# A change to a kernel

A Trainium2 kernel in raw Bass. Each change is traced through the code before it is run; then its result is given, and at the end why.

## The inputs

From the reference program:

~~~python
kernel_name = 'mk_seq_postln_d4_jaxref_r8_2ce64b'
~~~

The reference program's inputs, by name, type and shape:

~~~text
L0_attn_query: float32 [1, 2048, 128]
L0_attn_Wq: float32 [128, 128]
L0_attn_bq: float32 [128]
L0_attn_Wk: float32 [128, 128]
L0_attn_bk: float32 [128]
L0_attn_Wv: float32 [128, 128]
L0_attn_bv: float32 [128]
L0_attn_Wo: float32 [128, 128]
L0_attn_bo: float32 [128]
L0_ffn_router_w: float32 [8, 128]
L0_ffn_router_b: float32 [8]
L0_ffn_w1: float32 [8, 1024, 128]
L0_ffn_b1: float32 [8, 1024]
L0_ffn_w2: float32 [8, 128, 512]
L0_ffn_b2: float32 [8, 128]
L1_attn_Wq: float32 [128, 128]
L1_attn_bq: float32 [128]
L1_attn_Wk: float32 [128, 128]
L1_attn_bk: float32 [128]
L1_attn_Wv: float32 [128, 128]
L1_attn_bv: float32 [128]
L1_attn_Wo: float32 [128, 128]
L1_attn_bo: float32 [128]
L1_attn_decay_param: float32 []
L1_ffn_w1_w: float32 [512, 128]
L1_ffn_w1_s: float32 [512]
L1_ffn_w2_w: float32 [512, 128]
L1_ffn_w2_s: float32 [512]
L1_ffn_h1_w: float32 [512, 512]
L1_ffn_h1_s: float32 [512]
L1_ffn_h2_w: float32 [512, 512]
L1_ffn_h2_s: float32 [512]
L1_ffn_w3_w: float32 [128, 512]
L1_ffn_w3_s: float32 [128]
L2_attn_W_in: float32 [128, 256]
L2_attn_conv_x_w: float32 [4, 1, 128]
L2_attn_conv_x_b: float32 [128]
L2_attn_conv_z_w: float32 [4, 1, 128]
L2_attn_conv_z_b: float32 [128]
L2_attn_W_xdbl: float32 [128, 96]
L2_attn_W_dt: float32 [64, 128]
L2_attn_inv_dt: float32 [128]
L2_attn_D: float32 [128]
L2_attn_W_out: float32 [256, 128]
L2_attn_b_out: float32 [128]
L2_ffn_wqkv: float32 [2, 128, 1536]
L2_ffn_q_scale: float32 [2, 64]
L2_ffn_k_scale: float32 [2, 64]
L2_ffn_wo: float32 [2, 512, 128]
L2_ffn_ln_g: float32 [2, 128]
L2_ffn_ln_b: float32 [2, 128]
L2_ffn_w1: float32 [2, 128, 682]
L2_ffn_b1: float32 [2, 682]
L2_ffn_w2: float32 [2, 341, 128]
L2_ffn_b2: float32 [2, 128]
L3_attn_scaling: float32 [64]
L3_attn_qkv_w: float32 [1536, 128]
L3_attn_qkv_b: float32 [1536]
L3_attn_o_w: float32 [128, 1024]
L3_attn_o_b: float32 [128]
L3_ffn_w1_w: float32 [512, 128]
L3_ffn_w1_s: float32 [512]
L3_ffn_w2_w: float32 [512, 128]
L3_ffn_w2_s: float32 [512]
L3_ffn_h1_w: float32 [512, 512]
L3_ffn_h1_s: float32 [512]
L3_ffn_h2_w: float32 [512, 512]
L3_ffn_h2_s: float32 [512]
L3_ffn_w3_w: float32 [128, 512]
L3_ffn_w3_s: float32 [128]
~~~

## The kernel

This version passes the check below. Parts that the changes do not touch are left out, as marked.

~~~python
from contextlib import ExitStack
import numpy as np
import concourse.bass as bass
from concourse import mybir
F32 = mybir.dt.float32
BF16 = mybir.dt.bfloat16
F16 = mybir.dt.float16
I32 = mybir.dt.int32
U32 = mybir.dt.uint32
ALU = mybir.AluOpType
ACT = mybir.ActivationFunctionType
AX = mybir.AxisListType
T, P, NT, NB = 2048, 128, 16, 4
HID2 = 341
BLK3 = [(0, 128), (128, 128), (256, 85)]
SPEC = [
    ("ident", 128), ("bmask", 128), ("hmask", 16), ("sin", 16), ("cos", 16), ("ones", 128),
    ("b0", 384), ("bo0", 128), ("rb", 8), ("iota8", 8), ("mb1", 64), ("mb2", 128),
    ("l1bq", 1), ("l1bk", 1), ("l1bkv", 256), ("l1bo", 128), ("decay", 1), ("expn", 128), ("tri", 128),
    ("trow", 128), ("scol", 1),
    ("f1s1", 4), ("f1s2", 4), ("f1h1", 4), ("f1h2", 4), ("f1s3", 128),
    ("cxw", 4), ("czw", 4), ("cxb", 1), ("czb", 1), ("invdt", 1), ("Dp", 1), ("bout", 128), ("acol", 16),
# ... lines 23 to 26 left out
OFF, NC = {}, 0
# ... lines 28 to 30 left out
BSPEC = [("identb", 128), ("maskS", 192), ("selB", 2048), ("selC", 2048), ("selm", 1024)]
BOFF, NBC = {}, 0
# ... lines 33 to 35 left out
class Eng:
    def __init__(self, sem):
        self.sem, self.n, self.ops, self.seen = sem, 0, [], {}
    def wait(self, *after):
        for t in after:
            if t is None:
                continue
            if isinstance(t, list):
                self.wait(*t)
                continue
            sem, v = t
            if self.seen.get(id(sem), 0) < v:
                self.seen[id(sem)] = v
                self.ops.append(lambda e, s=sem, n=v: e.wait_ge(s, n))
    def run(self, fn, *after):
        self.wait(*after)
        self.ops.append(fn)
    def do(self, fn, *after):
        self.wait(*after)
        self.n += 1
        self.ops.append(lambda e: fn(e).then_inc(self.sem, 1))
        return (self.sem, self.n)
    @property
    def last(self):
        return (self.sem, self.n)
class Ring:
    def __init__(self, bufs):
        self.bufs, self.free, self.i = bufs, [[] for _ in bufs], 0
    def take(self):
        k = self.i % len(self.bufs)
        self.i += 1
        return k, self.bufs[k], self.free[k]
    def release(self, k, *tokens):
        self.free[k] = list(tokens)
def program(nc, A, out, upto=8):
    ctx = ExitStack()
    with ctx:
        def sb(name, shape, dt=F32):
            return ctx.enter_context(nc.sbuf_tensor(name, shape, dt))
        X = sb("X", [P, NT, P])
        XT = sb("XT", [P, T + 1])
        CB = sb("CB", [P, NC])
        CBB = sb("CBB", [P, NBC], BF16)
# ... lines 79 to 81 left out
        NWK = 21700
        WK = sb("WK", [P, NWK])
        WO2 = sb("WO2", [P, 256])
        XB = sb("XB", [P, 4, P])
        ST = sb("ST", [P, 4, 4, 6])
        MV = sb("MV", [P, 4, 4, 2])
        NR = sb("NR", [P, 3, 256])
        SX = sb("SX", [P, 32])
        PS = ctx.enter_context(nc.psum_tensor("PS", [P, 8, 512], F32))
        eye = CB[:, OFF["ident"][0]:OFF["ident"][0] + 128]
        def c(name, a=0, b=None, p0=0, p1=P):
            o, w = OFF[name]
            return CB[p0:p1, o + a:o + (w if b is None else b)]
        def cb(name, a=0, b=None, p0=0, p1=P):
            o, w = BOFF[name]
            return CBB[p0:p1, o + a:o + (w if b is None else b)]
        def wk(off, n):
            assert off + n <= NWK, (off, n)
            return WK[:, off:off + n]
        def sem(name):
            return ctx.enter_context(nc.semaphore(name))
        pe, act, dve, pool, sp = (Eng(sem(f"s_{n}")) for n in ("pe", "act", "dve", "pool", "sp"))
        engines = [pe, act, dve, pool, sp]
        def mm(o, l, r, start, stop, *after, sig=False, skip=False):
            f = lambda e: e.matmul(o, l, r, start=start, stop=stop, skip_group_check=skip)
            return pe.do(f, *after) if sig else pe.run(f, *after)
        def tr(o, i, *after, sig=False):
            f = lambda e: e.transpose(o, i, eye)
            return pe.do(f, *after) if sig else pe.run(f, *after)
        def av(o, i, func, *after, bias=0.0, scale=1.0):
            return act.do(lambda e: e.activation(o, i, func, bias=bias, scale=scale), *after)
        def tt(eng, o, a, b, op, *after):
            return eng.do(lambda e: e.tensor_tensor(o, a, b, op), *after)
        def ts(eng, o, a, s1, s2, op0, op1, *after):
            if op1 is None:
                return eng.do(lambda e: e.tensor_scalar(o, a, s1, None, op0), *after)
            return eng.do(lambda e: e.tensor_scalar(o, a, s1, s2, op0, op1), *after)
        def stt(o, a, s, b, op0, op1, *after):
            return dve.do(lambda e: e.scalar_tensor_tensor(out=o, in0=a, scalar=s, in1=b, op0=op0, op1=op1), *after)
        def cp(eng, o, i, *after):
            return eng.do(lambda e: e.tensor_copy(o, i), *after)
        def red(o, i, op, *after, negate=None):
            return dve.do(lambda e: e.tensor_reduce(o, i, AX.X, op, negate=negate), *after)
        def ms(eng, o, v, *after):
            return eng.do(lambda e: e.memset(o, v), *after)
        def rcp(o, i, *after):
            return dve.do(lambda e: e.reciprocal(o, i), *after)
        def load(dst, src, *after):
            s = sem(f"s_ld{load.n}")
            load.n += 1
            sp.run(lambda e: e.dma_start(dst, src).then_inc(s, 16), *after)
            return (s, 16)
        load.n = 0
        def barrier():
            ends = [e.last for e in (pe, act, dve, pool) if e.n]
            for e in (pe, act, dve, pool):
                e.wait(ends)
            return ends
        def rsqrt(o, v, n, slot, *after):
            a, b = NR[:, 0, slot:slot + n], NR[:, 1, slot:slot + n]
            t = dve.do(lambda e: e.tensor_single_scalar(a.bitcast(I32), v.bitcast(I32), 1, ALU.logical_shift_right), *after)
            t = ts(dve, o.bitcast(I32), a.bitcast(I32), -1.0, 1597463007.0, ALU.mult, ALU.add, t)
            for _ in range(3):
                t = tt(dve, a, o, o, ALU.mult, t)
                t = stt(b, a, -0.5, v, ALU.mult, ALU.mult, t)
                t = stt(o, b, 1.5, o, ALU.add, ALU.mult, t)
            return t
        def bank(b, n=512, p0=0, p1=P):
            return PS[p0:p1, b, 0:n]
        x_keep = nc.dram_tensor("x_keep", (P, T), F32, kind="Internal").ap()
# ... lines 152 to 166 left out
        def transpose_x(banks, shifted=False):
            if not shifted and "xt" in state:
                return state.pop("xt")
            rows = state.pop("rows", None)
            ring = Ring(banks)
            done = []
            for b in range(NB):
                k, bk, free = ring.take()
                for j in range(4):
                    t = tr(PS[:, bk, j * 128:(j + 1) * 128], X[:, 4 * b + j, :], d_cb, rows[b] if rows else state["x"], free, sig=(j == 3))
                if not shifted:
                    if b % 2:
                        u = av(XT[:, b * 512:(b + 1) * 512], bank(bk), ACT.Copy, t)
                    else:
                        u = cp(dve, XT[:, b * 512:(b + 1) * 512], bank(bk), t)
                    done.append(u)
                    ring.release(k, u)
                else:
                    u = cp(dve, XT[0:64, b * 512:(b + 1) * 512], bank(bk, p1=64), t)
                    v = av(XT[64:128, b * 512 + 1:(b + 1) * 512 + 1], bank(bk, p0=64), ACT.Copy, t)
                    done.append([u, v])
                    ring.release(k, u, v)
            return done
        def ln_stats(slot, y, tok):
            for j in range(4):
                s = dve.do(lambda e, j=j: e.bn_stats(ST[:, slot, j, :], y[:, j, :]), tok)
            for j in range(4):
                a = dve.do(lambda e, j=j: e.bn_aggr(MV[:, slot, j, :], ST[:, slot, j, :]), s)
            return a
        def ln_scale(slot, n, tok):
            var = NR[:, 2, slot * 4:slot * 4 + 4 * n]
            rs = NR[:, 2, 16 + slot * 4:16 + slot * 4 + 4 * n]
            s = ts(dve, var.rearrange("p (s j) -> p s j", j=4), MV[:, slot:slot + n, :, 1], 1e-5, None, ALU.add, None, tok)
            return rs, rsqrt(rs, var, 4 * n, slot * 4, s)
        def add_bias(row, *after):
            state["x"] = tt(pool, X[:, :, :], X[:, :, :], row.unsqueeze(1).broadcast_to([P, NT, P]), ALU.add, state["x"], pool.last, *after)
        def ln_block(b, src, src_tok, n):
            xs = X[:, 4 * b:4 * b + 4, :]
            t0 = tt(dve, xs, src, xs, ALU.add, src_tok, state["x"])
            a = ln_stats(b, xs, t0)
            if (b + 1) % n:
                return t0
            b0 = b + 1 - n
            rs, s = ln_scale(b0, n, a)
            off = NR[:, 2, 32 + 4 * b0:32 + 4 * b0 + 4 * n]
            o = stt(off.rearrange("p (s j) -> p s j", j=4), MV[:, b0:b0 + n, :, 0], -1.0, rs.rearrange("p (s j) -> p s j", j=4), ALU.mult, ALU.mult, s)
            rows = state.setdefault("rows", [None] * NB)
            for i in range(4 * n):
                t, r = 4 * b0 + i, rs[:, i:i + 1]
                if i % 2:
                    v = av(X[:, t, :], X[:, t, :], ACT.Identity, o, scale=r, bias=off[:, i:i + 1])
                else:
                    u = ts(dve, X[:, t, :], X[:, t, :], MV[:, t // 4, t % 4, 0:1], r, ALU.subtract, ALU.mult, s)
                if i % 4 == 3:
                    rows[t // 4] = [u, v]
            if b == NB - 1:
                state["x"] = [tok for r in rows for tok in r]
            return t0
        def l0_attn():
            wqkv, wo = W2[:, 0:384], W2[:, 384:512]
            Q, K, V = wk(0, 2048).rearrange("p (t f) -> p t f", t=NT), wk(2048, 2048).rearrange("p (t f) -> p t f", t=NT), wk(4096, NT * 129).rearrange("p (t f) -> p t f", t=NT)
            o = 4096 + NT * 129
            TMP = [wk(o + i * 512, 512) for i in range(2)]
# ... lines 230 to 232 left out
            R = wk(o, 576).rearrange("p (s f) -> p s f", s=4)
            o += 576
            QT, CQT = wk(o, 2048), wk(o + 2048, 2048)
            o += 4096
            NUM = [wk(o + i * 288, 288) for i in range(3)]
            o += 864
            AO = wk(o, 2048).rearrange("p (t f) -> p t f", t=NT)
            o += 2048
            SM = [wk(o + i * 64, 64) for i in range(2)]
            o += 128
            AT = QT
            xt = transpose_x([0, 1])
            one = ms(pool, V[:, :, 128], 1.0)
            add_bias(c("bo0"), xt)
            ring = Ring([2, 3])
            tmp, k4r = Ring(TMP), Ring(K4)
            kvd = None
            qd = []
            mid = {}
            proj = {}
            def project(t):
                k, bk, free = ring.take()
                proj[t] = (k, bk, mm(bank(bk, 384), XT[:, t * 128:(t + 1) * 128], wqkv, True, True, d_w2, xt[t // 4], free, sig=True))
            def first(t):
                k, bk, m = proj.pop(t)
                kt, tb, tfree = tmp.take()
                qk = tb[:, 0:256]
                a = tt(dve, qk, PS[:, bk, 0:256], c("b0", 0, 256), ALU.add, m, tfree)
                v = tt(dve, V[:, t, 0:128], PS[:, bk, 256:384], c("b0", 256, 384), ALU.add, m)
                ring.release(k, v, a)
                g = qk.rearrange("p (g d) -> p g d", d=8)
                sm = SM[t % 2]
                a = red(sm[:, 0:32], g, ALU.max, a)
                a = tt(dve, g, g, sm[:, 0:32].unsqueeze(2).broadcast_to([P, 32, 8]), ALU.subtract, a)
                mid[t] = (kt, g, av(qk, qk, ACT.Exp, a), v)
            def second(t):
                kt, g, a, v = mid.pop(t)
                sm = SM[t % 2]
                a = red(sm[:, 32:64], g, ALU.add, a)
                a = rcp(sm[:, 32:64], sm[:, 32:64], a)
                r = sm[:, 32:64].unsqueeze(2).broadcast_to([P, 32, 8])
                k_ = tt(dve, K[:, t, :].rearrange("p (g d) -> p g d", d=8), g[:, 16:32, :], r[:, 16:32, :], ALU.mult, a)
                q_ = tt(dve, Q[:, t, :].rearrange("p (g d) -> p g d", d=8), g[:, 0:16, :], r[:, 0:16, :], ALU.mult, a)
                tmp.release(kt, q_)
                qd.append(q_)
                kk, kb, kfree = k4r.take()
                sn, cs = c("sin", t, t + 1), c("cos", t, t + 1)
                ts(dve, kb[:, 0, :], K[:, t, :], sn, None, ALU.mult, None, k_, kfree)
                ts(dve, kb[:, 1, :], K[:, t, :], cs, None, ALU.mult, None, k_)
                a = ts(dve, K[:, t, :], K[:, t, :], -1.0, 1.0, ALU.mult, ALU.add, dve.last)
                ts(dve, kb[:, 2, :], K[:, t, :], sn, None, ALU.mult, None, a)
                a = ts(dve, kb[:, 3, :], K[:, t, :], cs, None, ALU.mult, None, a)
                for s in range(4):
                    m = mm(bank(4 + s, 129), kb[:, s, :], V[:, t, 0:129], t == 0, t == NT - 1, a, v, one, sig=(s == 3))
                k4r.release(kk, m)
                return m
            project(0)
            for t in range(NT + 1):
                if t + 1 < NT:
                    project(t + 1)
                if t < NT:
                    first(t)
                if t:
                    m = second(t - 1)
            kvd = m
            rd = []
            for s in range(4):
                tt(dve, R[:, s, 0:128], PS[:, 4 + s, 0:128], c("bmask"), ALU.mult, kvd)
                rd.append(ts(dve, R[:, s, 128:144], c("hmask"), PS[:, 4 + s, 128:129], None, ALU.mult, None, kvd))
            ring = Ring([0, 1])
            qt = []
            for b in range(NB):
                k, bk, free = ring.take()
                for j in range(4):
                    m = tr(PS[:, bk, j * 128:(j + 1) * 128], Q[:, 4 * b + j, :], qd[4 * b + j], free, xt if b < 2 else None, sig=(j == 3))
                s_ = slice(b * 512, (b + 1) * 512)
                u = av(QT[:, s_], bank(bk), ACT.Copy, m)
                w = ts(dve, CQT[:, s_], QT[:, s_], -1.0, 1.0, ALU.mult, ALU.add, u)
                ring.release(k, u)
                qt.append([u, w])
            ring = Ring([2, 3, 4, 5])
            nr = Ring(NUM)
            aod = []
            num = {}
            def numer(t):
                s_ = slice(t * 128, (t + 1) * 128)
                toks = []
                for br, src in enumerate((QT, CQT)):
                    k, bk, free = ring.take()
                    m = mm(bank(bk, 288), src[:, s_], R[:, 2 * br:2 * br + 2, :], True, True, rd, qt[t // 4], free, sig=True)
                    toks.append((k, bk, m))
                kn, nb, nfree = nr.take()
                N = [nb[:, 0:144], nb[:, 144:288]]
                pieces = [ts(dve, N[i], PS[:, bk, 0:144], c("sin", t, t + 1), None, ALU.mult, None, m, nfree) for i, (k, bk, m) in enumerate(toks)]
                for i, (k, bk, m) in enumerate(toks):
                    pieces[i] = stt(N[i], PS[:, bk, 144:288], c("cos", t, t + 1), N[i], ALU.mult, ALU.add, pieces[i])
                    ring.release(k, pieces[i])
                num[t] = (kn, nb, pieces)
            def quotient(t):
                kn, nb, pieces = num.pop(t)
                n2 = nb.rearrange("p (b f) -> p b f", b=2)
                den = n2[:, :, 128:144]
                a = ts(dve, den, den, 1e-6, None, ALU.max, None, pieces)
                a = rcp(den, den, a)
                nv = n2[:, :, 0:128].rearrange("p b (h d) -> p b h d", d=8)
                a = tt(dve, nv, nv, den.unsqueeze(3).broadcast_to([P, 2, 16, 8]), ALU.mult, a)
                a = tt(pool, AO[:, t, :], nb[:, 0:128], nb[:, 144:272], ALU.add, a)
                nr.release(kn, a)
                aod.append(a)
            for t in range(NT + 1):
                if t < NT:
                    numer(t)
                if t:
                    quotient(t - 1)
            ring = Ring([0, 1])
            last_q = pe.last
            ev = []
            for b in range(NB):
                k, bk, free = ring.take()
                for j in range(4):
                    m = tr(PS[:, bk, j * 128:(j + 1) * 128], AO[:, 4 * b + j, :], aod[4 * b + j], qt, free, sig=(j == 3))
                u = av(AT[:, b * 512:(b + 1) * 512], bank(bk), ACT.Copy, m, last_q)
                ring.release(k, u)
                ev.append(u)
            ring = Ring([6, 7])
            for b in range(NB):
                k, bk, free = ring.take()
# ... lines 360 to 363 left out
        def l0_ffn():
            XH, XL = wk(0, 1024).bitcast(F16), wk(1024, 1024).bitcast(F16)
            WH = [wk(2048 + e * 1536, 768).bitcast(F16) for e in range(8)]
            WL = [wk(2816 + e * 1536, 768).bitcast(F16) for e in range(8)]
            G3 = wk(14336, 1024).bitcast(BF16)
            GS = [wk(15360 + i * 512, 512) for i in range(2)]
            S1 = [wk(16384 + i * 512, 512) for i in range(3)]
            HF = [wk(17920 + i * 512, 512) for i in range(3)]
            HP = [wk(19456 + i * 512, 512).bitcast(F16).rearrange("p (s n) -> p s n", s=2) for i in range(4)]
            o = [19456]
            def small(n, w=8):
                o[0] += n
                return wk(o[0] - n, n).rearrange("p (t e) -> p t e", e=w)
            G, L, M8, IX, IF, O1, RG = (small(128) for _ in range(7))
            GW = small(64, 16)
            GP = small(768, 48).bitcast(BF16)
            MB1, MB2 = wk(21504, 64), wk(21568, 128)
            GT = XT
# ... lines 382 to 385 left out
            for b in range(NB):
# ... lines 387 to 395 left out
                xd.append(w)
            def split_parts(e, part):
                for src, o_, n in ((W0[:, e * 1024:(e + 1) * 1024], 0, 256), (W0[:, 8192 + e * 512:8192 + (e + 1) * 512], 1024, 128)):
                    yield src[:, part * n:(part + 1) * n], slice(o_ + part * n, o_ + (part + 1) * n)
            def split_high(e, part):
                for src, q_ in split_parts(e, part):
                    h = av(WH[e][:, q_], src, ACT.Copy, d_moe[e], scale=64.0)
                return h
            def split_low(e, part, h):
                for src, q_ in split_parts(e, part):
                    wd[e].append(stt(WL[e][:, q_], src, 64.0, WH[e][:, q_], ALU.mult, ALU.subtract, h))
# ... lines 407 to 439 left out
            gsr, s1r, hfr, hpr = Ring(GS), Ring(S1), Ring(HF), Ring(HP)
            def first(j):
                s_ = slice(j["b"] * 512, (j["b"] + 1) * 512)
                e, kb = j["e"], j["kb"]
                toks = []
                for r_, o_ in ((r1, kb * 128), (r2, 512 + kb * 128)):
                    k, bk, free = r_.take()
                    for i, (wt, x_) in enumerate(((WH, XH), (WL, XH), (WH, XL))):
                        m = mm(bank(bk), wt[e][:, o_:o_ + 128], x_[:, s_], i == 0, i == 2, wd[e], xd, free, sig=(i == 2))
                    toks.append((k, bk, m))
                j["gated"], j["up"] = toks
            def silu(j):
                e, kb = j["e"], j["kb"]
                k1, b1, m1 = j["gated"]
                ks, s1, sf = s1r.take()
                a = av(s1, bank(b1), ACT.Silu, m1, sf, bias=c("mb1", e * 8 + kb, e * 8 + kb + 1), scale=1.0 / 64)
                r1.release(k1, a)
                gs, gd = j["gate"]
                j["s1"] = (ks, s1, tt(pool, s1, s1, gs, ALU.mult, a, gd))
            def hidden(j):
                e, kb = j["e"], j["kb"]
                k2, b2, m2 = j["up"]
                ks, s1, a = j["s1"]
                kh, hf, ff = hfr.take()
                h = stt(hf, bank(b2), MB1[:, e * 8 + 4 + kb:e * 8 + 5 + kb], s1, ALU.add, ALU.mult, m2, a, ff, mb1)
                r2.release(k2, h)
                s1r.release(ks, h)
                kp, hb, pf = hpr.take()
                j["h"] = (kh, hf, kp, hb, av(hb[:, 0, :], hf, ACT.Copy, h, pf))
            def low(j):
                kh, hf, kp, hb, hh = j["h"]
                j["hl"] = tt(dve, hb[:, 1, :], hf, hb[:, 0, :], ALU.subtract, hh)
                hfr.release(kh, j["hl"])
            def second(j):
                e, kb = j["e"], j["kb"]
                _, _, kp, hb, _ = j["h"]
                for i, (wt, hx) in enumerate(((WH, 0), (WL, 0), (WH, 1))):
                    m = mm(j["acc"][1], wt[e][:, 1024 + kb * 128:1024 + (kb + 1) * 128], hb[:, hx, :], False, e == 7 and kb == 3 and i == 2, j["hl"], sig=(i == 2))
                hpr.release(kp, m)
                return m
# ... lines 480 to 540 left out
        def l1_attn():
            w = W2[:, 520:1032]
            QT, KT = wk(0, 2048), wk(2048, 2048)
            K, V = wk(4096, 2048).rearrange("p (t f) -> p t f", t=NT), wk(6144, 2048).rearrange("p (t f) -> p t f", t=NT)
            DT, QD = wk(8192, 128), wk(8320, 2048)
            DROW, SC = wk(10368, 128), wk(10496, 16)
            OT = wk(10896, 2048)
            TM = [wk(12944 + i * 512, 512) for i in range(4)]
# ... lines 549 to 588 left out
            MS = wk(14992, 2048).rearrange("p (t f) -> p t f", t=NT)
            PT = [wk(17040 + i * 512, 512) for i in range(2)]
# ... lines 591 to 609 left out
            def kv_product(p):
                kt, tb, x1, v = mid[p]
                x1 = stt(tb[:, 0:256], tb[:, 0:256], 0.0, tb[:, 256:512], ALU.max, ALU.add, x1)
                x1 = ts(dve, K[:, 2 * p:2 * p + 2, :], two(tb[:, 0:256]), SC[:, 6:7], None, ALU.mult, None, x1, d3)
                tr_.release(kt, x1)
                k, bk, free = ring3.take()
                for j in range(2):
                    t = 2 * p + j
                    m = mm(PS[:, bk, j * 128:(j + 1) * 128], K[:, t, :], V[:, t, :], True, True, x1, v, free, sig=(j == 1))
                mid[p] = (k, bk, m)
                kvd.append(v)
            def kv_state(p, md):
                k, bk, m = mid.pop(p)
                for j in range(2):
                    t = 2 * p + j
                    src = PS[:, bk, j * 128:(j + 1) * 128]
                    if t == 0:
                        md = cp(dve, MS[:, 1, :], src, m)
                    elif t < NT - 1:
                        md = stt(MS[:, t + 1, :], MS[:, t, :], SC[:, 7:8], src, ALU.mult, ALU.add, m, d4, md)
                ring3.release(k, md)
                return md
# ... lines 632 to 642 left out
            def scores(b):
                k, bk, free = rp.take()
                for j in range(4):
                    s_ = slice((4 * b + j) * 128, (4 * b + j + 1) * 128)
                    m = mm(PS[:, bk, j * 128:(j + 1) * 128], KT[:, s_], QT[:, s_], True, True, qd, kd, free, sig=(j == 3))
                kp, pb_, pf = ptr.take()
                a = tt(dve, four(pb_), four(bank(bk)), DT.unsqueeze(1).broadcast_to([P, 4, 128]), ALU.mult, m, d1, pf)
                rp.release(k, a)
                pd[b] = (kp, pb_, a)
# ... lines 652 to 725 left out
        def mamba():
            w_in, w_x, w_dt = W2[:, 1032:1288], W2[:, 1288:1384], W2[0:64, 1384:1512]
            PX, PZ = wk(0, 2051), wk(2051, 2051)
            o = 4102
            U, ZS = wk(o, 2048), wk(o + 2048, 2048)
            DE, DU = wk(0, 2048), W0[:, 6228:8276]
            LOW = wk(o + 4096, 2048)
            SPL = wk(o + 6144, 1024).bitcast(BF16)
            o += 7168
            RB = [wk(o + i * 2048, 2048) for i in range(5)]
            YA = RB[0]
            CS = [LOW[:, i * 512:(i + 1) * 512] for i in range(4)]
# ... lines 738 to 742 left out
            cd = {}
            def project(h, b):
                dst = (PX, PZ)[h]
                k, bk, free = ring.take()
                m = mm(bank(bk), w_in[:, h * 128:(h + 1) * 128], XT[:, b * 512:(b + 1) * 512], True, True, d_w2, xt[b], free, sig=True)
                cd[h, b] = av(dst[:, 1 + b * 512:1 + (b + 1) * 512], bank(bk), ACT.Copy, m)
                ring.release(k, cd[h, b])
            def conv(src, wn, tmp, j, a, n, *after):
                if not j:
                    return ts(dve, tmp[:, a:a + n], src[:, a:a + n], c(wn, 0, 1), None, ALU.mult, None, *after)
                return stt(tmp[:, a:a + n], src[:, a + j:a + j + n], c(wn, j, j + 1), tmp[:, a:a + n], ALU.mult, ALU.add, *after)
            BC = [None] * NB
# ... lines 755 to 759 left out
            def hidden(b):
                s_ = slice(b * 512, (b + 1) * 512)
                a = [cd[0, b], cd[0, min(b + 1, 3)], cd[0, max(b - 1, 0)], z]
                for j in range(4):
                    a = conv(PX, "cxw", RB[4], j, b * 512, 512, a)
                ud[b] = [a, av(U[:, s_], RB[4][:, s_], ACT.Silu, a, bias=c("cxb"))]
# ... lines 766 to 779 left out
            def last_part(b):
                s_ = slice(b * 512, (b + 1) * 512)
                p32, pm = RB[2][0:32, s_], RB[3][0:32, s_]
                l, a = low[b]
                a = tt(dve, p32, p32, pm, ALU.subtract, a)
                BC[b] = [a, l, av(SPL[64:96, s_], p32, ACT.Copy, a)]
            def delta(b):
                s_ = slice(b * 512, (b + 1) * 512)
                k, bk, free = ring.take()
                m = mm(bank(bk), w_dt, LOW[0:64, s_], True, True, BC[b], free, sig=True)
                a = av(E1[:, s_], bank(bk), ACT.Abs, m, iv, bias=inv2)
                r = ts(dve, DE[:, s_], bank(bk), inv2, 0.0, ALU.add, ALU.max, a, [u[0] for u in ud])
                ring.release(k, a, r)
                dd[b] = [a, r]
# ... lines 794 to 822 left out
            def scale_in(n, b):
                d = st[n]
                if not b:
                    d["h"] = rh.take()
                    d["a"] = ra.take()
                    d["e"] = av(d["a"][1], DE, ACT.Exp, dl, d["a"][2], scale=-float(n + 1))
                s_ = slice(b * 512, (b + 1) * 512)
                k, bk, free = rB.take()
                m = mm(bank(bk), cb("selB", n * 128, (n + 1) * 128), SPL[:, s_], True, True, BC, zs, d_cbb, free, sig=True)
                d["w"] = tt(dve, d["h"][1][:, s_], DU[:, s_], bank(bk), ALU.mult, m, d["h"][2])
                rB.release(k, d["w"])
            def scan(n):
                d = st[n]
                hb, da = d["h"][1], d["a"][1]
                d["s"] = dve.do(lambda e: e.tensor_tensor_scan(hb, da, hb, 0.0, ALU.mult, ALU.add), d["e"], d["w"])
                ra.release(d["a"][0], d["s"])
                d["done"] = []
            def scale_out(n, b):
                d = st[n]
                s_ = slice(b * 512, (b + 1) * 512)
                k, bk, free = rC.take()
                m = mm(bank(bk), cb("selC", n * 128, (n + 1) * 128), SPL[:, s_], True, True, free, sig=True)
                kc, cs, cf = csr.take()
                u = av(cs, bank(bk), ACT.Copy, m, cf, dl)
                rC.release(k, u)
                hb = d["h"][1]
                w_ = tt(pool, hb[:, s_], hb[:, s_], cs, ALU.mult, u, d["s"])
                csr.release(kc, w_)
                d["done"].append(w_)
            def total(n, b):
                if n < 0:
                    return
                d = st[n]
                m = mm(bank(4 + b), eye, d["h"][1][:, b * 512:(b + 1) * 512], n == 0, n == 15, d["done"][b], dd, sig=True)
                if b == 3:
                    rh.release(d["h"][0], m)
                return m
# ... lines 860 to 898 left out
        def l3_constants():
            wkv = W1[:, 1024:1536]
            SC, QBS, PICK = SX[:, 0:8], SX[:, 8:16], SX[64:66, 16:18]
# ... lines 902 to 917 left out
        def local_layer(l):
# ... lines 919 to 924 left out
            def take(n):
                o[0] += n
                return wk(o[0] - n, n)
            CT = take(2048).rearrange("p (t s d) -> p t s d", t=NT, s=2)
            SN = take(2048).rearrange("p (t s d) -> p t s d", t=NT, s=2)
            QK = [take(1024) for _ in range(2)]
            RO = [take(1024) for _ in range(2)]
            PB = take(1024)
            VV = [take(512).rearrange("p (h d) -> p h d", h=8) for _ in range(6)]
            QT = [take(512).rearrange("p (h n) -> p h n", h=4) for _ in range(2)]
            KZ = [take(1024).rearrange("p (h n) -> p h n", h=8) for _ in range(3)]
            PX = [take(1536).rearrange("p (h n) -> p h n", h=8) for _ in range(2)]
            PT = [take(1536).rearrange("p (h n) -> p h n", h=8)]
            OTT = take(512)
            SS, RS_ = take(32), take(32)
            NM = [take(8) for _ in range(2)]
            DEN = [take(16).rearrange("p (s h) -> p s h", s=2) for _ in range(2)]
# ... lines 942 to 959 left out
            def s0(t):
                d = tl[t]
                s_ = slice(t * 128, (t + 1) * 128)
                xd = [z0, xt[t // 4], xt[max(t * 128 - 1, 0) // 512]]
                k, bk, free = ra.take()
                mm(bank(bk), XT[:, s_], wqkv[:, 0:512], True, True, d_l2, xd, free)
                m = mm(bank(bk + 1), XT[:, s_], wqkv[:, 512:1024], True, True, sig=True)
                kq, qb_, qf = qkr.take()
                a = av(qb_.rearrange("p (b n) -> p b n", b=2), PS[:, bk:bk + 2, :], ACT.Copy, m, qf)
                ra.release(k, a)
                d["qk"] = (kq, qb_, a)
            def s0b(t):
                d = tl[t]
                kq, qb_, a = d["qk"]
                s_ = slice(t * 128, (t + 1) * 128)
                k, bk, free = rb.take()
                m = mm(bank(bk), XT[:, s_], wqkv[:, 1024:1536], True, True, free, sig=True)
                kv, vb, vf = vr.take()
                v = av(vb, PS[:, bk, :].rearrange("p (h d) -> p h d", h=8), ACT.Copy, m, vf)
                rb.release(k, v)
                d["v"] = (kv, vb, v)
            def s0c(t):
                d = tl[t]
                kq, qb_, a = d["qk"]
                kr, rbuf, rf = ror.take()
                sq = av(rbuf, qb_, ACT.Square, a, rf)
                d["ro"] = (kr, rbuf, sq)
# ... lines 987 to 1006 left out
            def s0w(t):
                d = tl[t]
                rbuf = d["ro"][1]
                r = tt(dve, rbuf, rbuf, PB, ALU.add, d["half"])
                hold["PB"] = r
                d["rot"] = r
# ... lines 1013 to 1056 left out
            def s3(t):
                d = tl[t]
                px, den = PX[t % 2], DEN[t % 2]
                lo = 0 if t else 64
                a = rcp(den[:, 1, :], den[:, 0, :], d["e"])
                for hg in range(2):
                    hs = slice(hg * 4, hg * 4 + 4)
                    d[("p", hg)] = tt(pool, px[:, hs, lo:192], px[:, hs, lo:192], den[:, 1, hs].unsqueeze(2).broadcast_to([P, 4, 192 - lo]), ALU.mult, a)
# ... lines 1065 to 1100 left out
            def s7(t):
                k, bk, free = rb.take()
                for j in range(4):
                    m = mm(bank(bk, 128), OTT[:, j * 128:(j + 1) * 128], wo[:, j, :], j == 0, j == 3, tl[t]["ott"], free, sig=(j == 3))
                hold["OTT"] = m
                x = tt(dve, X[:, t, :], X[:, t, :], bank(bk, 128), ALU.add, m, xt, state["kept"])
                rb.release(k, x)
                state["x"] = x
# ... lines 1109 to 1134 left out
            HN = wk(0, 2048)
            FH = [wk(2048 + i * 1536, 1536).rearrange("p (k n) -> p k n", k=3) for i in range(2)]
            GE = [wk(5120 + i * 512, 512) for i in range(3)]
# ... lines 1138 to 1145 left out
            YF = wk(10240, 2048).rearrange("p (s j f) -> p s j f", s=4, j=4)
# ... lines 1147 to 1214 left out
        def l3_attn():
            wq, wkv, ow = W1[:, 0:1024], W1[:, 1024:1536], W1[:, 1536:2560].rearrange("p (k f) -> p k f", k=8)
            K1 = wk(0, 4096).bitcast(F16).rearrange("p (g n) -> p g n", g=4)
            K2 = wk(4096, 4096).bitcast(F16).rearrange("p (g n) -> p g n", g=4)
            OT = wk(8192, 4096).rearrange("p (h n) -> p h n", h=8)
            PTB = [wk(12288 + i * 512, 512) for i in range(6)]
            OU = wk(19456, 512)
            QF = [wk(15360 + i * 512, 512) for i in range(2)]
            RC = XB[:, :, :].rearrange("p t f -> p (t f)")
            V = W0[:, 0:4096].rearrange("p (t g d) -> p t g d", t=NT, g=4)
            AC = [W0[:, 4096 + i * 512:4608 + i * 512] for i in range(4)]
            Q1 = [wk(16384 + i * 256, 256).bitcast(F16) for i in range(6)]
            Q2 = [wk(17920 + i * 256, 256).bitcast(F16) for i in range(6)]
            PM = [NR[:, 1, 64 + i * 32:96 + i * 32].rearrange("p (t h s) -> p t h s", t=4, h=2) for i in range(2)]
            NM = [NR[:, 1, 128 + i * 4:132 + i * 4].bitcast(BF16).rearrange("p (t h) -> p t h", h=2) for i in range(2)]
            xt = transpose_x([0, 1])
            add_bias(c("ob"), xt)
            WK2, scale, QBS, PICK, scd, qbd, pick, wd = state["l3"]
            room = [wk(19968 + i * 256, 256) for i in range(6)] + [W2[:, i * 256:(i + 1) * 256] for i in range(2)] + [W1[:, 2560 + i * 256:2816 + i * 256] for i in range(8)]
            K3 = [[room[g * 4 + b].bitcast(F16) for b in range(NB)] for g in range(4)]
            ring = Ring([4, 5, 6])
            k2z = ms(pool, K2[64:128, :, :], 0.0, pool.last)
            k2z = ms(pool, K2[64:66, :, :], 64.0, k2z)
            kd = [[] for _ in range(4)]
            vd = []
            def kproj(g, b):
                s_ = slice(b * 512, (b + 1) * 512)
                k, bk, free = ring.take()
                m = mm(bank(bk), WK2[:, g * 128:(g + 1) * 128], XT[:, s_], True, True, wd, xt[b], free, sig=True)
                hb = K3[g][b]
                a = av(K2[0:64, g, s_], bank(bk, p1=64), ACT.Identity, m, bias=c("kb", g, g + 1, p1=64))
                a1 = av(hb[64:128, :], bank(bk, p0=64), ACT.Identity, wd, bias=c("kb", g, g + 1, p0=64))
                a2 = stt(K1[64:128, g, s_], bank(bk, p0=64), c("kb", g, g + 1, p0=64), hb[64:128, :], ALU.add, ALU.subtract, a1)
                ring.release(k, a2)
                kd[g] += [a2, cp(dve, K1[0:64, g, s_], K2[0:64, g, s_], a)]
            def vproj(t):
                k, bk, free = ring.take()
                m = mm(bank(bk, 256), XT[:, t * 128:(t + 1) * 128], wkv[:, 256:512], True, True, free, xt[t // 4], sig=True)
                a = tt(dve, V[:, t, :, :], PS[:, bk, 0:256].rearrange("p (g d) -> p g d", g=4), c("vb").rearrange("p (g d) -> p g d", g=4), ALU.add, m)
                ring.release(k, a)
                vd.append(a)
            mr, sr, orr, misc = Ring([0, 2]), Ring([4, 5]), Ring([6]), Ring([7])
            mr.release(0, xt)
            nmr = [None, None]
            qr = [Ring([0, 1, 2]), Ring([3, 4, 5])]
            ptr, acr = Ring(PTB), Ring(AC)
            rcf = {"rc": None, "ot": None}
            jobs = [(b, pr) for b in range(NB) for pr in range(8)]
            info = {}
            qff = [None, None]
            def prefetch(job):
                b, pr = job
                g = pr // 2
                slot = pr % 2
                d = {"q": [None, None]}
                info[job] = d
                def qproj():
                    k, bk, free = misc.take()
                    m = mm(bank(bk), wq[:, pr * 128:(pr + 1) * 128], XT[:, b * 512:(b + 1) * 512], True, True, xt, d_l3w, free, sig=True)
                    d["f"] = av(QF[slot], bank(bk), ACT.Identity, m, qff[slot], qbd, scd, scale=scale, bias=QBS[:, pr:pr + 1])
                    misc.release(k, d["f"])
                def split(i):
                    kq, qi, qf = qr[i].take()
                    f_ = QF[slot][64 * i:64 * i + 64, :]
                    own, other = slice(64 * i, 64 * i + 64), slice(64 - 64 * i, 128 - 64 * i)
                    a1 = av(Q1[qi][own, :], f_, ACT.Copy, d["f"], qf)
                    a = cp(dve, Q1[qi][other, :], f_, d["f"], qf)
                    a2 = tt(dve if i else pool, Q2[qi][0:64, :], f_, Q1[qi][own, :], ALU.subtract, a1, zq[-1], qf)
                    qff[slot] = [a, a2] if i == 0 else qff[slot] + [a, a2]
                    d["q"][i] = (kq, qi, [a, a1], a2)
                def maxes(t, n):
                    k, bk, free = mr.take()
                    ts_ = slice(t * 128, (t + 1) * 128)
                    (_, q0, a0, _), (_, q1, a1, _) = d["q"]
                    mm(bank(bk), Q1[q0][0:64, ts_], K2[0:64, g, n * 512:(n + 1) * 512], True, True, a0, a1, kd[g], free)
                    m = mm(bank(bk + 1), Q1[q1][64:128, ts_], K3[g][n][64:128, :], True, True, sig=True)
                    r = red(PM[slot][:, t, :, n], PS[:, bk:bk + 2, :], ALU.max, m)
                    mr.release(k, r)
                    d["m"] = r
                def rowmax():
                    d["nm"] = red(NM[slot], PM[slot], ALU.max, d["m"], nmr[slot], negate=True)
                def row():
                    r = d["nm"]
                    k, bk, free = misc.take()
                    for t in range(4):
                        m = mm(PS[64:66, bk, t * 128:(t + 1) * 128], NM[slot][:, t, :], cb("identb"), True, True, r, free, sig=(t == 3))
                    nmr[slot] = m
                    for i in range(2):
                        kq, qi, a, a2 = d["q"][i]
                        u = av(Q2[qi][64:66, :], PS[64:66, bk, :], ACT.Copy, m, zq, pick, scale=PICK[:, i:i + 1])
                        d[("r", i)] = [u, a, a2]
                    misc.release(k, u)
                steps = [qproj, lambda: (split(0), split(1))]
# ... lines 1308 to 1312 left out
            def finish(b):
                h = {}
                def product(j):
                    if not j:
                        h["bank"] = misc.take()
                    k, bk, free = h["bank"]
                    for pr in range(8):
                        m = mm(PS[:, bk, j * 128:(j + 1) * 128], OT[:, pr, j * 128:(j + 1) * 128], ow[:, pr, :], pr == 0, pr == 7, rcf["otd"], free, sig=(j == 3 and pr == 7))
                    rcf["ot"] = m
                def norm():
                    k, bk, _ = h["bank"]
                    misc.release(k, ln_block(b, PS[:, bk, :].rearrange("p (t f) -> p t f", t=4), rcf["ot"], 1))
                return [lambda: product(0), lambda: product(1), lambda: product(2), lambda: product(3), norm]
            def divide(pr, ac, acd, ou):
                h = {}
                def den():
                    h["bank"] = misc.take()
                    k, bk, free = h["bank"]
                    for i in range(2):
                        h["m"] = mm(PS[64 * i:64 * i + 64, bk, :], c("ones", 0, 64), ac[i][1], True, True, acd[i], free, sig=True)
                        acr.release(ac[i][0], h["m"])
                def part(j):
                    k, bk, _ = h["bank"]
                    s_ = slice(j * 128, (j + 1) * 128)
                    r = rcp(RC[:, s_], PS[:, bk, s_], h["m"])
                    if j == 3:
                        misc.release(k, r)
                    h["r"] = r
                    if j == 3:
                        r = tt(pool, OT[:, pr, :], OU, RC, ALU.mult, r, ou, rcf["ot"])
                        rcf["rc"] = rcf["otd"] = r
                return [den, lambda: part(0), lambda: part(1), lambda: part(2), lambda: part(3)]
            prep = [prefetch(j) for j in jobs] + [[], []]
            for b in range(NB):
                kproj(0, b)
# ... lines 1348 to 1351 left out
            while steps or load_kv:
                for todo in (steps, load_kv):
                    if todo:
                        todo.pop(0)()
            sr.release(0, ring.free[0])
            sr.release(1, ring.free[1])
            orr.release(0, ring.free[2])
            PREP = {6: (0,), 7: (0, 1), 8: (0, 1), 9: (1,), 10: (0, 1), 11: (1,0), 12: (1, 1), 13: (1,), 14: (1,), 15: (1,)}
            TAIL = (1, 2, 3, 4, 5, 11, 12, 13, 14, 15)
            tail = []
            for ji, job in enumerate(jobs):
# ... lines 1363 to 1368 left out
                pend = None
                def pv(kt, pts):
                    for i, (kp, p_, a) in enumerate(pts):
                        m = mm(PS[64 * i:64 * i + 64, ob, :], V[:, kt, g, :], p_, kt == 0, kt == 15, a, vd[kt], of, sig=True)
                        eng = pool if i else dve
                        if kt == 0:
                            u = cp(eng, ac[i][1], p_, a, ac[i][2], pool.last)
                        else:
                            u = tt(eng, ac[i][1], ac[i][1], p_, ALU.add, a, acd[i])
                        acd[i] = u
                        ptr.release(kp, m, u)
                    return m
                for kt in range(NT):
                    pts = []
                    for i in range(2):
                        kq, qi, a, _ = d["q"][i]
                        k, bk, free = sr.take()
                        s_ = slice(kt * 128, (kt + 1) * 128)
                        mm(bank(bk), K1[:, g, s_], Q1[qi], True, False, d[("r", i)], kd[g], k2z, free)
                        m = mm(bank(bk), K2[:, g, s_], Q2[qi], False, True, sig=True)
                        if kt == NT - 1:
                            qr[i].release(kq, m)
                        kp, p_, pf = ptr.take()
                        a = av(p_, bank(bk), ACT.Exp, m, pf, scale=1.0 / 64)
                        sr.release(k, a)
                        pts.append((kp, p_, a))
                    if pend:
                        pv(*pend)
                    pend = (kt, pts)
                    n1, n2 = prep[ji + 1], prep[ji + 2]
                    for todo in PREP.get(kt, (0,)):
                        todo = (n1, n2)[todo]
                        if todo:
                            todo.pop(0)()
                    if kt in TAIL and tail:
                        tail.pop(0)()
                m = pv(*pend)
                ou = av(OU, bank(ob), ACT.Copy, m, rcf["rc"])
                orr.release(ko, ou)
                assert not tail and not n1
                tail = divide(pr, ac, acd, ou)
                if pr == 7:
                    tail += finish(b)
            for s in tail:
                s()
        A_wout = [WO2[:, 0:128], WO2[:, 128:256]]
        phases = [l0_attn, l0_ffn, l1_attn, lambda: tern(W1[:, :], d_f1, "f1"), mamba,
                  lambda: (local_layer(0), barrier(), local_layer(1)), l3_attn, lambda: tern(W0[:, 6228:11860], d_f3, "f3")]
# ... lines 1417 to 1419 left out
        pool.wait(d_cb)
        for i_, ph in enumerate(phases[:upto]):
            ph()
            if i_ + 1 < len(phases) and i_ not in (0, 4):
                state["xt"] = transpose_x([0, 1])
            ends = barrier()
# ... lines 1426 to 1439 left out
        def _(eng):
            for op in sp.ops:
                op(eng)
        @block.tensor
        def _(eng):
            for op in pe.ops:
                op(eng)
        @block.scalar
        def _(eng):
            for op in act.ops:
                op(eng)
        @block.vector
        def _(eng):
            for op in dve.ops:
                op(eng)
        @block.gpsimd
        def _(eng):
            for op in pool.ops:
                op(eng)
def cols(v):
    return np.ascontiguousarray(v.reshape(-1, P).T)
def rows(v):
    return np.broadcast_to(v.reshape(1, -1), (P, v.size))
def tall(a):
    k = a.shape[0] // P
    return np.ascontiguousarray(a.reshape(k, P, -1).transpose(1, 0, 2).reshape(P, -1))
def pad_rows(a, n=P):
    o = np.zeros((n,) + a.shape[1:], a.dtype)
    o[:a.shape[0]] = a
    return o
def twice(a):
    return np.concatenate([a, a], 0)
# ... lines 1472 to 1524 left out
    q_, k_ = ar[:, None], np.arange(192)[None] - 64
# ... lines 1526 to 1535 left out
        for part in range(3):
# ... lines 1537 to 1565 left out
def kernel(**inputs):
    import concourse.bacc as _bacc
    from concourse.bass_utils import run_bass_kernel_spmd as _run
    arrays = lay_out({k: np.asarray(v) for k, v in inputs.items()})
    nc = _bacc.Bacc("TRN2", target_bir_lowering=False, num_devices=1)
    aps = {k: nc.dram_tensor(f"in_{k}", v.shape, mybir.dt.from_np(v.dtype), kind="ExternalInput").ap() for k, v in arrays.items()}
    out = nc.dram_tensor("out_0", (T, P), F32, kind="ExternalOutput").ap()
    program(nc, aps, out)
    r = _run(nc, [{f"in_{k}": v for k, v in arrays.items()}], core_ids=[0])
    return r.results[0]["out_0"].reshape(1, T, P)
~~~

## The check

Each version is built for the chip and then run in the instruction-level simulator with its race detector on. The run must end, and the outputs must be finite and agree with the reference within bounds. A version can fail by a data race, a semaphore race, a deadlock, NaN or inf, wrong values, a read of memory that it has not written, or a refusal by the build. The simulator fills memory that was never written with NaN and refuses most reads of bytes that still belong to an earlier tile.

## Change 1, to the kernel above

~~~diff
--- before.py
+++ after.py
@@ -1245,8 +1245,9 @@
                 a = av(K2[0:64, g, s_], bank(bk, p1=64), ACT.Identity, m, bias=c("kb", g, g + 1, p1=64))
                 a1 = av(hb[64:128, :], bank(bk, p0=64), ACT.Identity, wd, bias=c("kb", g, g + 1, p0=64))
                 a2 = stt(K1[64:128, g, s_], bank(bk, p0=64), c("kb", g, g + 1, p0=64), hb[64:128, :], ALU.add, ALU.subtract, a1)
-                ring.release(k, a2)
-                kd[g] += [a2, cp(dve, K1[0:64, g, s_], K2[0:64, g, s_], a)]
+                a3 = av(K1[0:64, g, s_], bank(bk, p1=64), ACT.Identity, m, bias=c("kb", g, g + 1, p1=64))
+                ring.release(k, a2, a3)
+                kd[g] += [a2, a3]
             def vproj(t):
                 k, bk, free = ring.take()
                 m = mm(bank(bk, 256), XT[:, t * 128:(t + 1) * 128], wkv[:, 256:512], True, True, free, xt[t // 4], sig=True)
@@ -1323,6 +1324,14 @@
                     k, bk, _ = h["bank"]
                     misc.release(k, ln_block(b, PS[:, bk, :].rearrange("p (t f) -> p t f", t=4), rcf["ot"], 1))
                 return [lambda: product(0), lambda: product(1), lambda: product(2), lambda: product(3), norm]
+            def finish_last(b):
+                def part(pr):
+                    for j in range(4):
+                        js = slice(j * 128, (j + 1) * 128)
+                        for p in pr:
+                            m = mm(PS[:, j, 0:128], OT[:, p, js], ow[:, p, :], p == 0, p == 7, rcf["otd"], mr.free[0], mr.free[1], sig=(p == 7 and j == 3))
+                    rcf["ot"] = m
+                return [lambda: part(range(7)), lambda: part(range(7, 8)), lambda: ln_block(b, PS[:, 0:4, 0:128], rcf["ot"], 1)]
             def divide(pr, ac, acd, ou):
                 h = {}
                 def den():
@@ -1407,7 +1416,10 @@
                 orr.release(ko, ou)
                 assert not tail and not n1
                 tail = divide(pr, ac, acd, ou)
-                if pr == 7:
+                if ji == len(jobs) - 1:
+                    early, last, norm = finish_last(b)
+                    tail = tail[:1] + [early] + tail[1:] + [last, norm]
+                elif pr == 7:
                     tail += finish(b)
             for s in tail:
                 s()
~~~

### Trace

1. The diff, hunk by hunk.
- Hunk 1, `kproj`: the VectorE copy `cp(dve, K1[0:64, g, s_], K2[0:64, g, s_], a)` becomes a ScalarE activation `a3` from `bank(bk, p1=64)`, banks 4, 5, 6 of `ring`. The release gains `a3`; `kd[g]` gets `[a2, a3]`. Semaphores `s_act`, `s_dve`, `s_pe`.
- Hunk 2: new `finish_last(b)`, matmuls into `PS[:, j, 0:128]` for banks 0 to 3, reading `OT` and `ow`, waiting on `rcf["otd"]`, `mr.free[0]`, `mr.free[1]`; then `ln_block` on `PS[:, 0:4, 0:128]`.
- Hunk 3: for `ji == 31` (b = 3, pr = 7) the tail becomes den, early, part 0 to 3, last, norm.

2. Hunk 1, operands and value. `a3` has the same source, bias and function as `a`, and an F16 SBUF output on partitions 0 to 63. ScalarE may read PSUM. The values equal those the old copy took from `K2[0:64]`, so `K1[0:64]` holds the same bytes.

3. Hunk 1, neighbours on bank `bk`. ScalarE now runs `a`, `a1`, `a3`; VectorE runs `a2` after `a1`. `a3` waits only on `m`, so `a2` and `a3` can overlap. Do they collide? `a2` reads partitions 64 to 127 (quadrants 2, 3), `a3` reads 0 to 63 (quadrants 0, 1). The Trainium skill, page "PSUM — Partial Sum Buffer", states that collisions go by bank and 32-partition quadrant and that two engines in different quadrants of one bank were measured clean. Their writes are disjoint halves of `K1`. No collision on that rule.

4. Hunk 1, waits that left with the copy. The copy waited on `a`, and its token in `kd[g]` covered `K2[0:64]` for the readers in `maxes` and the `kt` loop. Now `kd[g]` holds `a2` and `a3`. If `a` is `s_act` value n, `a1` is n+1 and `a3` is n+2. Each `do` adds 1 at completion, so n+2 is reached only when the first n+2 activations are complete, given that ScalarE's queue is strict FIFO, as the same page states. `a2` also waits on n+1. `K2[0:64]` and `hb[64:128]` stay covered. Bank reuse: trips use banks 4, 5, 6, 4; the fourth matmul waits on `free = [a2, a3]` of the first, covering all four readers.

5. Earlier use of the `K1` bytes, `wk(0, 4096)`, belongs to the previous phase, and `ends = barrier()` follows every phase; ScalarE waits there too. `sr.release(0, ring.free[0])` and its two siblings pass the lists on.

6. Hunk 3, selection. `jobs` has 32 entries; only `ji == 31` takes the new branch, b = 0 to 2 keep `finish(b)`. `divide` returns five steps and the list is drained by `for s in tail: s()` after the loop, so the ten positions of `TAIL` do not bound it.

7. Early step, reads. `part(range(7))` reads `OT[:, 0:7, :]`. `rcf["otd"]` is evaluated at call time, after `den` of pr = 7 and before its `part(3)`. It then holds the GpSimd token of `divide` for ji = 30, drained at kt = 5 of job 31, which wrote `OT[:, 6, :]`. Writes for pr = 0 to 5 of b = 3 have lower `s_pool` values, and each was complete earlier through the chain `ou` waits `rcf["rc"]`, next write waits `ou`. All seven slices are written before the read.

8. Early step, banks 0 to 3. Who used them last? `mr = Ring([0, 2])` with `bank(bk)` and `bank(bk + 1)` in `maxes`, read by `red(PM..., PS[:, bk:bk + 2, :])`, released as `mr.release(k, r)`. The `assert not tail and not n1` in job 30 shows that the prefetch of job 31 was fully issued, and `prep` ends with two empty lists. So `mr.free[0]` and `mr.free[1]` hold the last reductions over banks 0–1 and 2–3, and every new matmul lists both. The list of prefetch steps and the binding of `ob` are left out; the printed rings put `sr` on 4, 5, `orr` on 6 and `misc` on 7.

9. Accumulation groups. Bank j gets `start` at p = 0 and `stop` at p = 7. Four groups are open at once, each in its own bank: j = 0 runs p = 0 to 6, then j = 1, 2, 3. A start clears the bits of its own bank only, so bank 1's start leaves bank 0's partial sum intact. Between early and last the tensor queue gets nothing: `den` came before, on bank 7, and `part(0..3)` issue VectorE reciprocals of bank 7 and one GpSimd product. In the last step p = 7 accumulates in each bank. Output is 128 fp32 columns, within one bank; `ow[:, p, :]` and `OT[:, p, js]` are the operands of `finish`.

10. Does the write of `OT[:, 7, :]` race with the early reads? `tt(pool, OT[:, pr, :], OU, RC, ..., rcf["ot"])` writes slice 7; early reads slices 0 to 6, disjoint bytes. What does `rcf["ot"]` hold now? In early p never equals 7, so `sig` is False, `mm` returns the result of `pe.run`, which is None, and `rcf["ot"] = None`. `wait` skips None. The product therefore loses its wait on the final matmul of `finish(2)`, whose matmuls read `OT[:, 7, :]`.

11. Is that write-after-read still ordered? The lost token T is an `s_pe` value from the tail drained in job 24. The product still waits on `r`, the reciprocal, which waits on `h["m"]` of `den` in job 31, an `s_pe` value far above T. The Trainium skill, page "TensorE: Matmul & The Clock Gate", states that matmuls start and end in program order. The GpSimd queue also already waited on T itself in `divide` for job 24 (pr = 0), whose `part(3)` ran in job 25 with `rcf["ot"]` = T. The dropped wait was redundant.

12. Last step. `rcf["otd"]` is now the token of the `OT[:, 7, :]` write, and the first matmul (j = 0, p = 7) waits on it. `sig` is True at j = 3, so `rcf["ot"]` is a real token; in-order completion covers banks 0 to 2.

13. Norm step. `ln_block(3, PS[:, 0:4, 0:128], rcf["ot"], 1)` adds a [128, 4, 128] source to `X[:, 12:16, :]`. The middle dimension steps 512 elements inside a partition row of 4096, a view like the `PS[:, bk:bk + 2, :]` of `maxes`; it is the single PSUM input, fp32. Bank j holds token tile j, matching `X[:, 12 + j, :]`. Columns 0 to 127 of each bank were written by the groups.

14. After the phase. `transpose_x([0, 1])` starts a fresh ring with empty `free` and writes banks 0 and 1 before the barrier. Previously the last product sat in bank 7; now banks 0 to 3 are read by `t0` of block 3. Is the first transpose, into bank 0, ordered after that read? It waits on `rows[0]` and `d_cb` only, provided `rows` is in `state`, and `ln_block` sets it by `setdefault`. `rows[0]` are the tokens from `finish(0)`, issued in job 8, long since met. On the tensor queue the transposes directly follow the last matmul of step 12, and `t0` starts when that matmul signals.

15. Is that call reached? `l3_attn` is `i_ = 6`; `7 < 8` and `6 not in (0, 4)`, so it runs, and `"xt"` was popped at the start of `l3_attn`. Trip b = 0 writes `PS[:, 0, 0:128]` at j = 0, trip b = 1 writes bank 1 after `rows[1]`, also old. No wait on `s_dve` at or above `t0` precedes them; the first comes at b = 2, through `free`. The evacuation `cp(dve, XT...)` waits on the transpose, which orders nothing for `t0`.

16. Weighing. Steps 3, 4 and 11 close. Steps 14 and 15 leave a TensorE write to banks 0 and 1, same bytes, unordered against the VectorE read `t0`, on every schedule. The race detector should report this before wrong values in rows 12 and 13 can reach the comparison. The forecast is a data race on PSUM.

Verdict before the run: it fails with a data race (chance of passing: 4 in 100).

### Result

The version failed with a data race.

~~~text
PsumBankConflict: PSUM bank conflict (core 0): DVE READ(PS) and the earlier PE WRITE(PS) both use PSUM bank 0, partitions 0-31, and nothing orders them: the earlier instruction is PE instruction #9059 and engine DVE is only synchronized with PE instructions through #9055.
Prior Instruction I-12206 :  PE Matmult out=[dt.float32@PS_set+384:[[4096, 128], [1, 128]]] in=[dt.float32@CB_set:[[3301, 128], [1, 128]], dt.float32@X_set+384:[[2048, 128], [1, 128]]] start_tensor_calc=True stop_tensor_calc=True is_transpose=True tile_size=(128, 128) tile_position=(0, 0)  update:S[s_pe]++1
Current Instruction I-25813 : DVE TensorTensor wait:S[s_pe]>=4009 out=[dt.float32@X_set+1536:[[2048, 128], [1, 512]]] in=[dt.float32@PS_set:[[4096, 128], [512, 4], [1, 128]], dt.float32@X_set+1536:[[2048, 128], [1, 512]]] op=AluOpType.add  update:S[s_dve]++1
~~~

## Trying a fix

Steps 14 and 15 found this fault. PE #9059 is the fourth transpose of trip b = 0 (`PS_set+384`); the DVE read is `t0`, waiting `s_pe` 4009, which covers only #9055. A repair must separate them: banks 4 and 5, whose last readers PE awaited in `pv`, need no wait.

~~~diff
--- before.py
+++ after.py
@@ -1434,5 +1434,5 @@
             ph()
             if i_ + 1 < len(phases) and i_ not in (0, 4):
-                state["xt"] = transpose_x([0, 1])
+                state["xt"] = transpose_x([4, 5] if i_ == 6 else [0, 1])
             ends = barrier()
             if i_ == 0:
~~~

After `l3_attn` the transposes no longer touch banks 0 to 3, which `t0` reads. The last score banks are 4 and 5; `pv` at kt = 15 makes PE wait on both exponentials that read them, so their reuse is ordered. Trips 2 and 3 wait on `free`, and `barrier()` covers the next phase. The remaining risk is a later fault hidden by this stop, such as a value error in `tern`; it looks small. Chance of passing: 93 in 100.

The patched version passed the check.

The run confirms that banks 4 and 5 remove the reported conflict and that the rest of change 1 passes with it; no run tested a hunk alone, and the patched version was not run on a chip. The patch cures the fault: the transposes write banks that `t0` does not read. It adds no wait and gives up no part of the change.

## Why change 1 failed

The deciding rule comes from the message and agrees with the Trainium skill page "PSUM — Partial Sum Buffer": two engines may not touch one bank and quadrant unordered. The same `transpose_x` call did not meet this fault in the passing kernel because `finish` used bank 7 of `misc`, which these transposes never write.

A chip can meet the same fault (not run): that page reports a collision error with wrong reads, and the j = 0 transposes of trips 0 and 1 can overwrite the columns that `t0` reads for tiles 12 and 13.

The trace in hindsight. Steps 14 and 15 decided it by following the banks past the phase end into `transpose_x([0, 1])`. The message confirms step 14's adjacency and step 13's stride (`[512, 4]` in a row of 4096). Step 16's "same bytes" holds for the j = 0 transposes; the pair reported is j = 3, columns 384 to 511, a bank conflict on other bytes. Step 8 rested partly on left-out lines (the prefetch steps, `ob`) and said so. Step 16's "rows 12 and 13" are token tiles 12 and 13 of `X`. The patched version keeps `a3`, and `part(range(7))` still leaves `None` in `rcf["ot"]`, so its pass agrees with steps 3, 4 and 11, though it tests none of them alone.

To carry over. When a change moves a PSUM result to other banks, find the next access to those banks by another engine, including code issued before the barrier with a fresh ring, and check that it is ordered after the last reader, by its own wait or through an earlier wait in its queue.
